# A change to a kernel

A Trainium2 kernel in raw Bass. Each change is traced through the code before it is run; then its result is given, and at the end why.

## The inputs

From the reference program:

~~~python
kernel_name = 'mk_decoder_preln_d2_seqx_r8_0beab3'
~~~

The reference program's inputs, by name, type and shape:

~~~text
x: float32 [4, 256, 256]
ctx_2048: float32 [4, 256, 256]
L0_attn_weight_qkv: float32 [384, 256]
L0_attn_weight_proj: float32 [256, 256]
L0_ffn_w1: float32 [1024, 256]
L0_ffn_w2: float32 [256, 1024]
L1_attn_W_dq: float32 [256, 64]
L1_attn_W_uq: float32 [64, 256]
L1_attn_q_ln_g: float32 [64]
L1_attn_q_ln_b: float32 [64]
L1_attn_W_dkv: float32 [256, 64]
L1_attn_W_ukv: float32 [64, 512]
L1_attn_kv_ln_g: float32 [64]
L1_attn_kv_ln_b: float32 [64]
L1_attn_W_o: float32 [256, 256]
L1_xattn_Wq: float32 [256, 256]
L1_xattn_bq: float32 [256]
L1_xattn_Wkv: float32 [256, 512]
L1_xattn_bkv: float32 [512]
L1_xattn_Wp: float32 [256, 256]
L1_xattn_bp: float32 [256]
L1_ffn_w_cls: float32 [64, 256]
L1_ffn_bias: float32 [64]
L1_ffn_w_gate_up: float32 [32, 256, 256]
L1_ffn_w_down: float32 [32, 128, 256]
~~~

## The kernel

This version passes the check below. Parts that the changes do not touch are left out, as marked.

~~~python
import concourse.bass as bass
from concourse import mybir
from contextlib import ExitStack
F32 = mybir.dt.float32
BF16 = mybir.dt.bfloat16
I16 = mybir.dt.int16
F16 = mybir.dt.float16
U32 = mybir.dt.uint32
ALU = mybir.AluOpType
ACT = mybir.ActivationFunctionType
AX = mybir.AxisListType
P = 128
NB, SEQ, D = 4, 256, 256
NT = NB * SEQ // P
KD = D // P
H, HD = 16, 16
FF = 1024
KF = FF // P
LOW = 64
NE, NROUTE, TOPK, CAP = 32, 64, 8, 128
DUMP = NB * SEQ
ROWS = DUMP + CAP
WS, EG = 16, 8
YB, LAG5 = 6, 6
LIST_AT = [0, 0, 0, 8]
EARLY = 6
STEPS_B = 36
ROWLEAD = 7
COMBINE = (4, 9, 14, 19, 24, 29, 30, 31)
SCATTER = [e for e in range(NE) if e not in COMBINE]
ROW = D + NE
ROUND = 12582912.0
INT_AS_F16 = 2.0 ** 24
NEG = -1.0e30
LN255 = 5.541263545158426
EPS = 1e-5
PARITY_ORDER = [0, 2, 4, 6, 1, 3, 5, 7]
IN_ORDER = list(range(NT))
def decoder_kernel(nc, x_in, ctx_in, ctxT_in, wqkvT_in, wprojT_in, w1T_in, w2T_in, wdq_in, wuq_in, qg_in, qb_in,
                   wdkv_in, wukv_in, kvg_in, kvb_in, woT_in, wq_in, bq_in, wkv_in, bkv_in, wp_in, bp_in,
                   wclsT_in, rbias_in, wgu_in, wdown_in, out):
    es = ExitStack()
    with es:
        def sb(name, shape, dt=F32):
            return es.enter_context(nc.sbuf_tensor(name, shape, dt))
        def sem(name):
            return es.enter_context(nc.semaphore(name))
        x_rows = nc.dram_tensor("x_rows", [ROWS, ROW], F32, kind="Internal").ap()
        sums = [nc.dram_tensor(f"sums{i}", [ROWS, D], F32, kind="Internal").ap() for i in range(2)]
        ps = es.enter_context(nc.psum_tensor("ps", [P, 8, 512], F32))
        X = sb("X", [P, NT, D])
        XN = sb("XN", [P, NT, D])
        XT = sb("XT", [P, KD, NT * P])
        AT = sb("AT", [P, NT, D])
        stats = sb("stats", [P, NT, 6])
        mv = sb("mv", [P, NT, 2])
        veps = sb("veps", [P, NT])
        rstd = sb("rstd", [P, NT])
        neghalf = sb("neghalf", [P, 16])
        roundc = sb("roundc", [P, 2])
        identf = sb("identf", [P, P])
        identb = sb("identb", [P, P], BF16)
        causal = sb("causal", [P, P], BF16)
        kone = sb("kone", [P, 4])
        onesf = sb("onesf", [P, P])
        zeros = sb("zeros", [P, 4 * D])
        table = sb("table", [P, 3])
        ctx_sb = sb("ctx_sb", [P, NT, D])
        big = sb("big", [P, 4096])
        ctxT = big[:, 0:2048].rearrange("p (k c) -> p k c", k=KD)
        w1t = big[:, 2048:3072].bitcast(BF16).rearrange("p (k c) -> p k c", k=KD)
        w2t = big[:, 3072:4096].bitcast(BF16).rearrange("p (k c) -> p k c", k=KF)
        KT5 = big[:, :].bitcast(BF16).rearrange("p (h c) -> p h c", h=H // 2)
        wqkvT = sb("wqkvT", [P, KD, 384])
        wprojT = sb("wprojT", [P, KD, D])
        wdown2 = sb("wdown2", [P, KD, 2 * LOW])
        wupq = sb("wupq", [P, 4, 4, 32])
        wupk = sb("wupk", [P, 4, 4, 32])
        wuv = sb("wuv", [P, D])
        lng = sb("lng", [P, 1])
        lnb = sb("lnb", [P, 1])
        woT4 = sb("woT4", [P, 4, D])
        wq5 = sb("wq5", [P, KD, D])
        wkv5 = sb("wkv5", [P, KD, 2 * D])
        wp5 = sb("wp5", [P, KD, D])
        wclsT = sb("wclsT", [P, KD, NROUTE])
        bqr = sb("bqr", [P, D])
        bkvr = sb("bkvr", [P, 2 * D])
        bpr = sb("bpr", [P, D])
        rbias = sb("rbias", [P, NROUTE])
        A = sb("A", [P, 16384])
        qkv = A[:, 0:3072].rearrange("p (t c) -> p t c", t=NT)
        prod = [A[:, 3072 + 2560 * j:3072 + 2560 * (j + 1)].rearrange("p (s c) -> p s c", s=10) for j in range(2)]
        w1stage = A[:, 8192:10240].rearrange("p (k c) -> p k c", k=KD)
        w2stage = A[:, 10240:12288].rearrange("p (k c) -> p k c", k=KF)
        QT4 = A[:, 0:4096].rearrange("p (g c) -> p g c", g=4)
        KT4 = A[:, 4096:8192].rearrange("p (g c) -> p g c", g=4)
        V4 = A[:, 8192:12288].rearrange("p (t h c) -> p t h c", t=NT, h=H)
        E4 = [A[:, 12288 + 1536 * i:13824 + 1536 * i].rearrange("p (r c) -> p r c", r=4) for i in range(2)]
        E4.append(XT[:, :, :].rearrange("p k c -> p (k c)")[:, 0:1536].rearrange("p (r c) -> p r c", r=4))
        OQ4 = XT[:, :, :].rearrange("p k c -> p (k c)")[:, 1536:2048].rearrange("p (i n c) -> p i n c", i=2, c=32)
        ON4 = A[:, 15360:15872].rearrange("p (i n c) -> p i n c", i=2, c=32)
        r4 = sb("r4", [P, 2, 8])
        MM4 = AT[:, 0:4, :].rearrange("p t c -> p (t c)").rearrange("p (t c) -> p t c", t=NT)
        CN = A[:, 15360:16384].rearrange("p (t c) -> p t c", t=NT)
        CNT = XN[:, 0:4, :].rearrange("p t c -> p (t c)")
        XTs = A[:, 15872:16384].rearrange("p (s k c) -> p s k c", s=2, k=KD)
        QT5 = ctx_sb[:, :, :].rearrange("p t c -> p (t c)").bitcast(BF16).rearrange("p (s j e c) -> p s j e c", s=2, j=H // 2, e=2)
        Y5 = A[:, 4096:4096 + 512 * YB].bitcast(I16).rearrange("p (b c) -> p b c", b=YB)
        PT5 = A[:, 8192:8192 + 512 * YB].bitcast(I16).rearrange("p (b k c) -> p b k c", b=YB, k=8)
        PT5h = A[:, 8192:8192 + 512 * YB].bitcast(F16).rearrange("p (b k c) -> p b k c", b=YB, k=8)
        WG = A[:, 0:512 * WS].rearrange("p (s k c) -> p s k c", s=WS, k=KD)
        WD = A[:, 8192:8192 + 256 * WS].rearrange("p (s c) -> p s c", s=WS)
        XE = A[:, 12288:12288 + 8 * ROW].rearrange("p (s c) -> p s c", s=8)
        XET = A[:, 14592:15104].rearrange("p (s k c) -> p s k c", s=2, k=KD)
        SG = AT[:, 0, :].rearrange("p (s c) -> p s c", s=2)
        HE = AT[:, 1, :].rearrange("p (s c) -> p s c", s=2)
        YE = A[:, 15104:16128].rearrange("p (s c) -> p s c", s=4)
        SUM = A[:, 0:2 * NT * D].rearrange("p (a t c) -> p a t c", a=2, t=NT)
        big16 = big[:, :].bitcast(F16)
        token6 = big16[:, 0:DUMP]
        HOT = big[:, 512:1536].bitcast(BF16).rearrange("p (i t) -> p i t", i=2)
        YP = big[:, 1536:2304].bitcast(BF16).rearrange("p (i a c) -> p i a c", i=2, a=3)
        REST = big[:, 2304:2304 + D]
        slotf = big[:, 2560:2560 + NE]
        SC = sb("SC", [P, 8, 4, H])
        mx1 = sb("mx1", [P, 8, H])
        rs1 = sb("rs1", [P, 8, H])
        E2 = A[:, 4352:5376].rearrange("p (i e c) -> p i e c", i=2, e=2)
        nm2 = sb("nm2", [P, 2, 2])
        b2 = sb("b2", [P, 2, 2])
        sum2 = sb("sum2", [P, 2, 2])
        r2 = sb("r2", [P, 2, 2])
        wsum = sb("wsum", [P, 2])
        wmean = sb("wmean", [P, 2])
        wrec = sb("wrec", [P, 2])
        w127 = sb("w127", [P, 2])
        am3 = sb("am3", [P, NT])
        qs3 = sb("qs3", [P, NT])
        dq3 = sb("dq3", [P, NT])
        QX = sb("QX", [P, NT, D], BF16)
        QXT = A[:, 4096:4352].bitcast(BF16).rearrange("p (s k c) -> p s k c", s=2, k=KD)
        G3 = A[:, 0:2048].rearrange("p (s c) -> p s c", s=2)
        am3b = sb("am3b", [P, NT])
        qs3b = sb("qs3b", [P, NT])
        dq3b = sb("dq3b", [P, NT])
        QH = A[:, 2048:3072].bitcast(BF16).rearrange("p (s c) -> p s c", s=2)
        QHT = A[:, 3072:4096].bitcast(BF16).rearrange("p (s k c) -> p s k c", s=2, k=KF)
        st4 = sb("st4", [P, 2 * NT, 6])
        mv4 = sb("mv4", [P, 2 * NT, 2])
        ve4 = sb("ve4", [P, 2 * NT])
        rs4 = sb("rs4", [P, 2 * NT])
        KV = sb("KV", [P, NT, 2 * D])
# ... lines 154 to 165 left out
        VI = sb("VI", [P, NT, D], F16)
# ... lines 167 to 199 left out
        names = """x_loaded w0_loaded ctx_loaded w_loaded w1_loaded w2_loaded low_loaded rows_ready
# ... lines 201 to 208 left out
            k5T_loaded wo_psum xo_ready xbias_ready x4T_psum x4T_ready q5pad_ready q5_psum uq5_ready q5_step q5i_ready q5T_loaded
            s5_psum max5_ready bias5_ready exp5_ready p5V_done r5_ready o5_ready at5T_psum at5T_ready wp_psum xp_ready x5T_psum x5T_ready lg_ready
            lg_psum step6 exp6_ready router_ready pos6_psum const6_ready onehot_ready grid_psum diag_ready list_psum list_step list_ready
            xeT_psum xeT_ready gu_psum silu_ready he_ready ye_psum ye_ready part_step comb_psum sums_added out_stored""".split()
        S = {n: sem(n) for n in names}
# ... lines 214 to 219 left out
        def row(ap):
            return ap.partition_broadcast(P)
        G4 = NB * 4
        SETS4 = (4, 6, 0)
        SUB_READY, P_READY = 10, 13
        SLOTS4 = [("o", u) for u in range(5)] + [("wo", 1)] + [("o", u) for u in range(5, 8)] + [("xT", 1)] + [("o", 8), ("o", 9), ("q5", 1)] + [("o", u) for u in range(10, G4)]
        def bank4(kind, u):
            return 2 + SLOTS4.index((kind, u)) % 2
        def wait_bank4(eng, kind, u):
            i = SLOTS4.index((kind, u))
            if i >= 2:
                before, w = SLOTS4[i - 2]
                eng.wait_ge(S[{"o": "oq4_ready", "wo": "xo_ready", "xT": "x4T_ready", "q5": "uq5_ready"}[before]], w + 1)
        U5 = H * NT
        LN_ORDER = [("q", 0), ("q", 1)]
        for q in range(NT + 1):
            LN_ORDER += [("q", q + 2)] * (q + 2 < NT) + [("r", q - 1)] * (q >= 1)
        def ln(kind, t):
            return LN_ORDER.index((kind, t)) + 1
        def at_unit(n, h):
            q, rest = (n - LAG5) // H, (n - LAG5) % H
            return q if n >= LAG5 and rest == h else None
        AT_H, WO_H, WP_H, X4_H, Q5_H, X5_H, LG_H = 2, 4, 6, 8, 10, 12, 14
        SIDE5 = []
# ... lines 244 to 247 left out
        SIDE_READ = {"at": "at5T_ready", "wp": "xp_ready", "wo": "xo_ready", "x5": "x5T_ready", "x4": "x4T_ready", "lg": "lg_ready", "q5": "uq5_ready"}
        def wait_side_read(eng, i):
            if 0 <= i < len(SIDE5):
                kind, t = SIDE5[i]
                eng.wait_ge(S[SIDE_READ[kind]], t + 1)
        def ye_count(e):
            return e + 1 + sum(c <= e for c in COMBINE)
        def wait_scattered(eng, e):
            j = SCATTER.index(e)
            eng.wait_ge(ye_added[j % 2], 16 * (j // 2 + 1))
        def wait_pos(eng, semaphore, count):
            if not isinstance(count, int) or count > 0:
                eng.wait_ge(semaphore, count)
        def qkv_heads(t, lo, n):
            return qkv[:, t, :].rearrange("p (g c) -> p g c", g=4)[:, :, lo:lo + n]
        def score_products(eng, e, j, done, queries=range(4)):
            for iq in queries:
                eng.wait_ge(S["qkv_ready"], 2 * iq + j + 1)
                for ik in range(iq + 1):
                    q = qkv_heads(2 * iq + j, 0, 64).rearrange("p g (r d) -> p g r d", d=HD)
                    k = qkv_heads(2 * ik + j, 64, HD).unsqueeze(2).to_broadcast([P, 4, 4, HD])
                    o = prod[j][:, iq * (iq + 1) // 2 + ik, :].rearrange("p (g r d) -> p g r d", g=4, d=HD)
                    e.tensor_tensor(o, q, k, ALU.mult).then_inc(done, 1)
        def value_products(eng, e, j, done):
            for iq in range(4):
                for ik in range(iq + 1):
                    w = SC[:, j * 4 + iq, ik, :].rearrange("p (g r) -> p g r", g=4).unsqueeze(3).to_broadcast([P, 4, 4, HD])
                    vv = qkv_heads(2 * ik + j, 80, HD).unsqueeze(2).to_broadcast([P, 4, 4, HD])
                    o = prod[j][:, iq * (iq + 1) // 2 + ik, :].rearrange("p (g r d) -> p g r d", g=4, d=HD)
                    e.tensor_tensor(o, vv, w, ALU.mult).then_inc(done, 1)
        @block.sync
        def _(sp):
# ... lines 280 to 308 left out
            def load_weights(e):
                sp.dma_start(WG[:, e % WS, :, :], wgu_in[e, :, :].rearrange("(k p) c -> p k c", p=P)).then_inc(wg_loaded[e % 4], 16)
                sp.dma_start(WD[:, e % WS, :], wdown_in[e, :, :]).then_inc(wg_loaded[e % 4], 16)
# ... lines 312 to 316 left out
            def query_T(t):
                sp.wait_ge(S["q5i_ready"], t + 1)
                if t >= 2:
                    sp.wait_ge(S["q5pad_ready"], 2 * (t - 1))
                sp.dma_start_transpose(QR5[:, t % 2, :, :], kpart_rows[:, t, :]).then_inc(S["q5T_loaded"], 16)
            def store_rows(t):
                sp.wait_ge(S["xn_ready"], 4 * NT + ln("r", t))
                sp.dma_start(x_rows[t * P:(t + 1) * P, 0:D], XN[:, t, :]).then_inc(S["rows_ready"], 16)
            query_T(0)
            query_T(1)
            for n in range(U5):
                sp.wait_ge(S["exp5_ready"], n + 1)
                if n >= YB:
# ... lines 330 to 335 left out
                if q is not None and q + 2 < NT:
                    query_T(q + 2)
            sp.wait_ge(S["p5V_done"], U5)
            for e in range(4):
                load_weights(e)
# ... lines 341 to 360 left out
        def _(pool):
# ... lines 362 to 390 left out
            def norm_rstd(n):
                for s in range(2):
                    tiles = slice(s, NT, 2) if n == 1 else slice(4 * s, 4 * s + 4)
                    pool.wait_ge(S["aggr_ready"], n * NT + 4 * (s + 1))
                    g.tensor_scalar(veps[:, tiles], mv[:, tiles, 1], EPS, None, ALU.add).then_inc(S["rstd_e"], 1)
                    pool.wait_ge(S["rstd_e"], 2 * n + s + 1)
                    g.tensor_tensor(rstd[:, tiles], veps[:, tiles], neghalf[:, 0:4], ALU.pow).then_inc(S["rstd_ready"], 1)
# ... lines 398 to 443 left out
            for t in range(NT):
                g.tensor_tensor(KV[:, t, D:2 * D], KV[:, t, D:2 * D], rv, ALU.mult).then_inc(S["vint_ready"], 1)
                pool.wait_ge(S["vint_ready"], 2 * t + 1)
                g.tensor_scalar(VI[:, t, :], KV[:, t, D:2 * D], ROUND, -ROUND, ALU.add, ALU.add).then_inc(S["vint_ready"], 1)
            pool.wait_ge(S["out2_psum"], NB)
            g.memset(ctx_sb[:, :, :], 0.0).then_inc(S["pads_ready"], 1)
            def ln_rstd(kind, lo, hi):
                first = ln(kind, lo)
                pool.wait_ge(S["aggr_ready"], 4 * NT + first + hi - lo - 1)
                g.tensor_scalar(veps[:, lo:hi], mv[:, lo:hi, 1], EPS, None, ALU.add).then_inc(S["rstd_e"], hi - lo)
                pool.wait_ge(S["rstd_e"], 8 + NT + first + hi - lo - 1)
                g.tensor_tensor(rstd[:, lo:hi], veps[:, lo:hi], neghalf[:, 0:hi - lo], ALU.pow).then_inc(S["rstd_ready"], hi - lo)
            def ln_apply(kind, t):
                pool.wait_ge(S["rstd_ready"], 8 + ln(kind, t))
                g.tensor_scalar(XN[:, t, :], X[:, t, :], mv[:, t, 0:1], rstd[:, t:t + 1], ALU.subtract, ALU.mult).then_inc(S["xn_ready"], 1)
            def add_bp(t):
                pool.wait_ge(S["xn_ready"], 4 * NT + ln("q", t))
                g.tensor_tensor(X[:, t, :], X[:, t, :], bpr[:, :], ALU.add).then_inc(S["xbias_ready"], 1)
# ... lines 462 to 470 left out
            for q in range(NT + 1):
# ... lines 472 to 486 left out
                if q + 2 < NT:
# ... lines 488 to 497 left out
                    g.tensor_copy(kpart[:, t, :, 1:3, :], kpart[:, t, :, 0:1, :].to_broadcast([P, H, 2, HD])).then_inc(S["q5i_ready"], 1)
            pool.wait_ge(S["s5_psum"], U5)
            g.iota(token6, pattern=[[1, DUMP]], base=0, channel_multiplier=0, allow_small_or_imprecise_dtypes=True).then_inc(S["const6_ready"], 1)
            def gather(e):
                if e % EG == 0:
                    pool.wait_ge(S["list_ready"], 2 * (e // EG + 1))
                if e >= 8:
                    pool.wait_ge(S["ye_ready"], ye_count(e - 8))
                g.indirect_dma_start(out=XE[:, e % 8, :], out_offset=None, in_=x_rows,
                                     in_offset=bass.IndirectOffsetOnAxis(ap=slot_token[:, e:e + 1], axis=0),
                                     bounds_check=ROWS - 1, oob_is_err=True).then_inc(xe_loaded[e % 8], 16)
            def scatter(e):
                j = SCATTER.index(e)
                pool.wait_ge(S["ye_ready"], ye_count(e))
                if j >= 2:
                    wait_scattered(pool, SCATTER[j - 2])
                g.indirect_dma_start(out=sums[j % 2], out_offset=bass.IndirectOffsetOnAxis(ap=slot_token[:, e:e + 1], axis=0),
                                     in_=YE[:, e % 4, :], in_offset=None, bounds_check=ROWS - 1,
                                     oob_is_err=True, compute_op=ALU.add).then_inc(ye_added[j % 2], 16)
# ... lines 517 to 525 left out
        def _(act):
            a = nc.scalar
            def copy_T(m, s, t):
                act.wait_ge(S["tp_psum"], m * NT + s + 1)
                a.activation(XT[:, :, t * P:(t + 1) * P], ps[:, s % 2, 0:D].rearrange("p (k c) -> p k c", k=KD), ACT.Copy).then_inc(S["tp_ready"], 1)
# ... lines 531 to 585 left out
            for t in range(NT):
                act.wait_ge(S["v4_psum"], t + 1)
                a.activation(V4[:, t, :, 0:HD], ps[:, 2 + t % 2, 0:D].rearrange("p (h c) -> p h c", h=H), ACT.Copy).then_inc(S["v4_ready"], 1)
            def route_exp(lo, hi, count):
                act.wait_ge(S["step6"], count)
                a.activation(L6[:, lo:hi, :], L6[:, lo:hi, :], ACT.Exp).then_inc(S["exp6_ready"], 1)
            def side_copy(slot, bank, lo, done):
                a.activation(XTs[:, slot, :, :], ps[:, bank, lo:lo + D].rearrange("p (k c) -> p k c", k=KD), ACT.Copy).then_inc(S[done], 1)
            for n in range(2 * G4):
# ... lines 595 to 599 left out
                if n == 19:
                    act.wait_ge(S["x4T_psum"], 2)
                    for t in range(2):
                        side_copy(t, bank4("xT", 1), t * D, "x4T_ready")
            for n in range(U5 + LAG5 + H):
                q = (n - LAG5) // H
                bank = 6 + (q + 1) % 2
                if n == U5:
                    route_exp(0, EARLY, 2)
                if at_unit(n, AT_H) is not None and q >= 1:
                    act.wait_ge(S["at5T_psum"], q)
                    if q >= 2:
                        act.wait_ge(S["lg_psum"], q - 1)
                    else:
                        act.wait_ge(S["q5_psum"], 1)
                    side_copy(0, bank, 0, "at5T_ready")
# ... lines 616 to 626 left out
                if at_unit(n, LG_H) is not None and q >= 1:
                    act.wait_ge(S["lg_psum"], q)
                    a.activation(LG5[:, q - 1, :], ps[:, bank, D:D + NROUTE], ACT.Copy).then_inc(S["lg_ready"], 1)
                if n < U5:
                    h, q = n % H, n // H
                    act.wait_ge(S["bias5_ready"], n + 1)
# ... lines 633 to 667 left out
        def _(pe):
            T = nc.tensor
            pe.wait_ge(S["const_ready"], 17)
            def to_T(m, s, src, ready, count):
                c = m * NT + s + 1
                pe.wait_ge(ready, count)
                if c > 2:
                    pe.wait_ge(S["tp_ready"], c - 2)
                for k in range(KD):
                    last = T.transpose(ps[:, s % 2, k * P:(k + 1) * P], src[:, k * P:(k + 1) * P], identf[:, :])
                last.then_inc(S["tp_psum"], 1)
            def project(m, s, t, bank, w, n, done, free, free_count):
                pe.wait_ge(S["tp_ready"], m * NT + s + 1)
                if free is not None and free_count > 0:
                    pe.wait_ge(free, free_count)
                for k in range(KD):
                    last = T.matmul(ps[:, bank, 0:n], XT[:, k, t * P:(t + 1) * P], w[:, k, 0:n], start=(k == 0), stop=(k == KD - 1))
                last.then_inc(done, 1)
# ... lines 686 to 752 left out
                    pe.wait_ge(S["qhT_ready"], u + 1)
                    if u >= 1:
                        pe.wait_ge(S["x_ready"], 2 * NT + u)
                    for k in range(KF):
                        last = T.matmul(ps[:, 7, 0:D], QHT[:, u % 2, k, :], w2t[:, k, :], start=(k == 0), stop=(k == KF - 1))
                    last.then_inc(S["out3_psum"], 1)
            pe.wait_ge(S["low_loaded"], 16 * 9)
            for s in range(NT + 1):
                if s < NT:
                    to_T(2, s, XN[:, s, :], S["xn_ready"], 3 * NT + s + 1)
                if s >= 1:
                    project(2, s - 1, s - 1, 2 + (s - 1) % 4, wdown2, 2 * LOW, S["low_psum"], S["cn_ready"], 2 * (s - 4))
            for s in range(NT):
                pe.wait_ge(S["cn_ready"], 2 * (s + 1))
                if s >= 2:
                    pe.wait_ge(S["cnT_ready"], s - 1)
                T.transpose(ps[:, s % 2, 0:P], CN[:, s, :], identf[:, :]).then_inc(S["cnT_psum"], 1)
            pe.wait_ge(S["cnT_ready"], NT)
            for j in range(8):
                half, g = j // 4, j % 4
                cols = slice(half * 512, (half + 1) * 512)
                if j >= 3:
                    pe.wait_ge(S["upq_ready"], j - 2)
                    pe.wait_ge(S["upk_ready"], j - 2)
                bank = 2 + 2 * (j % 3)
                T.matmul(ps[:, bank, :], wupq[0:LOW, g, :, :].rearrange("p r c -> p (r c)"), CNT[0:LOW, cols], start=True, stop=True).then_inc(S["upq_psum"], 1)
                T.matmul(ps[:, bank + 1, :], wupk[LOW:P, g, :, :].rearrange("p r c -> p (r c)"), CNT[LOW:P, cols], start=True, stop=True).then_inc(S["upk_psum"], 1)
            pe.wait_ge(S["vmax_ready"], 1)
            for k in range(KD):
                last = T.transpose(ps[:, 0, k * P:(k + 1) * P], vmax[:, k * P:(k + 1) * P], identf[:, :])
            last.then_inc(S["vstat_psum"], 1)
            pe.wait_ge(S["vscale_ready"], 4)
            for a in range(2):
                for k in range(KD):
                    last = T.matmul(ps[:, 1, (a * KD + k) * P:(a * KD + k + 1) * P], svb[:, a * KD + k, :], identf[:, :], start=True, stop=True)
            last.then_inc(S["vstat_psum"], 1)
            for t in range(NT):
                if t == 0:
                    pe.wait_ge(S["upq_ready"], 7)
                    pe.wait_ge(S["upk_ready"], 7)
                if t >= 2:
                    pe.wait_ge(S["v4_ready"], t - 1)
                T.matmul(ps[:, 2 + t % 2, 0:D], CNT[LOW:P, t * P:(t + 1) * P], wuv[LOW:P, :], start=True, stop=True).then_inc(S["v4_psum"], 1)
            def heads4(buf, g, b, lo, hi):
                return [buf[32 * r:32 * r + 32, g, b * SEQ + lo:b * SEQ + hi] for r in range(4)]
            pe.wait_ge(S["upq_ready"], 8)
            pe.wait_ge(S["upk_ready"], 8)
            pe.wait_ge(S["v4_ready"], NT)
            pe.wait_ge(S["pads_ready"], 8)
            pe.wait_ge(S["vrow_ready"], 1)
            for i in range(G4):
                b, g = i // 4, i % 4
                base = 4 * (i % 2)
                if i >= 2:
                    pe.wait_ge(S["max4_ready"], 2 * (i - 1))
                q0, q1, k0, k01 = heads4(QT4, g, b, 0, P), heads4(QT4, g, b, P, SEQ), heads4(KT4, g, b, 0, P), heads4(KT4, g, b, 0, SEQ)
                for r in range(4):
                    T.matmul(ps[:, base + r, SEQ:2 * SEQ], identb[:, :], causal[:, :].unsqueeze(1).to_broadcast([P, 2, P]), start=True, stop=True)
                for r in range(4):
                    T.matmul(ps[:, base + r, P:P + SEQ], q1[r], k01[r], start=False, stop=True, skip_group_check=True)
                for r in range(4):
                    last = T.matmul(ps[:, base + r, P + SEQ:2 * SEQ], q0[r], k0[r], start=False, stop=True, skip_group_check=True)
                last.then_inc(S["s4_psum"], 1)
            for b in range(NB):
                pe.wait_ge(S["max4_ready"], 2 * (G4 - 1) if b < NB - 1 else 2 * G4)
                for t in range(2):
                    last = T.transpose(ps[:, b, t * P:(t + 1) * P], MM4[:, 2 * b + t, :], identf[:, :])
                last.then_inc(S["m4T_psum"], 1)
            def out_proj(t, bank, lo):
                for g in range(4):
                    last = T.matmul(ps[:, bank, lo:lo + D], QT4[:, g, t * P:(t + 1) * P], woT4[:, g, :], start=(g == 0), stop=(g == 3))
                last.then_inc(S["wo_psum"], 1)
            def side_T(source, bank, lo, done):
                for k in range(KD):
                    last = T.transpose(ps[:, bank, lo + k * P:lo + (k + 1) * P], source[:, k * P:(k + 1) * P], identf[:, :])
                last.then_inc(S[done], 1)
            def side_project(slot, w, cols, bank, lo, done, bias=None):
                if bias is not None:
                    T.matmul(ps[:, bank, lo:lo + cols], onesf[0:1, :], bias[0:1, :], start=True, stop=False)
                for k in range(KD):
                    last = T.matmul(ps[:, bank, lo:lo + cols], XTs[:, slot, k, :], w[:, k, 0:cols], start=(k == 0 and bias is None), stop=(k == KD - 1))
                last.then_inc(S[done], 1)
            pe.wait_ge(S["w_loaded"], 16 * 10)
            for i in range(G4 + 2):
                if i < G4:
                    b, g = i // 4, i % 4
                    pe.wait_ge(S["qm4_ready"], max(b + 1, min(i + 1, 2)))
                    if i >= 1:
                        pe.wait_ge(S["exp4_ready"], 2 * i - 1)
                    q01, q1, k0, k1 = heads4(QT4, g, b, 0, SEQ), heads4(QT4, g, b, P, SEQ), heads4(KT4, g, b, 0, P), heads4(KT4, g, b, P, SEQ)
                    for r in range(4):
                        T.matmul(ps[:, SETS4[(2 * i + r // 2) % 3] + r % 2, P:P + SEQ], k0[r], q01[r], start=True, stop=True)
                    for r in range(4):
                        last = T.matmul(ps[:, SETS4[(2 * i + r // 2) % 3] + r % 2, 0:P], k1[r], q1[r], start=True, stop=True)
                        if r % 2 == 1:
                            last.then_inc(S["s4T_psum"], 1)
                if i >= 2:
                    u = i - 2
                    b, g = u // 4, u % 4
                    e = E4[u % 3]
                    bank = bank4("o", u)
                    pe.wait_ge(S["mask4_ready"], 2 * u + 2)
                    if u < 2:
                        pe.wait_ge(S["qm4_ready"], 3 + u)
                    wait_bank4(pe, "o", u)
                    for r in range(4):
                        T.matmul(ps[32 * r:32 * r + 32, bank, 0:SEQ], V4[:, 2 * b, 4 * g + r, :], e[:, r, P:P + SEQ], start=True, stop=False)
                    for r in range(4):
                        last = T.matmul(ps[32 * r:32 * r + 32, bank, P:SEQ], V4[:, 2 * b + 1, 4 * g + r, :], e[:, r, 0:P], start=False, stop=True)
                    last.then_inc(S["o4_psum"], 1)
                    if u == 4:
                        wait_bank4(pe, "wo", 1)
                        pe.wait_ge(S["on4_ready"], 4)
                        for t in range(2):
                            out_proj(t, bank4("wo", 1), t * D)
                    if u == 7:
                        wait_bank4(pe, "xT", 1)
                        for t in range(2):
                            pe.wait_ge(S["xn_ready"], 4 * NT + ln("q", t))
                            side_T(XN[:, t, :], bank4("xT", 1), t * D, "x4T_psum")
                    if u == 9:
                        wait_bank4(pe, "q5", 1)
                        for t in range(2):
                            pe.wait_ge(S["x4T_ready"], t + 1)
                            side_project(t, wq5, D, bank4("q5", 1), t * D, "q5_psum")
            def early_positions():
                pe.wait_ge(S["router_ready"], 1)
                T.matmul(ps[:, 3, 0:EARLY * NE], lower[:, :], mr6[:, 0:EARLY, :].rearrange("p t e -> p (t e)"), start=True, stop=False)
                for t in range(EARLY - 1):
                    later = EARLY - 1 - t
                    T.matmul(ps[:, 3, (t + 1) * NE:EARLY * NE], onesb[:, :], mr6[:, t:t + 1, :].to_broadcast([P, later, NE]), start=False, stop=(t == EARLY - 2))
                for t in range(EARLY):
                    last = T.matmul(ps[:, 3, EARLY * NE:NT * NE], onesb[:, :], mr6[:, t:t + 1, :].to_broadcast([P, NT - EARLY, NE]), start=(t == 0), stop=False)
                last.then_inc(S["pos6_psum"], 1)
            pe.wait_ge(S["oq4_ready"], G4)
            pe.wait_ge(S["uq5_ready"], 2)
            pe.wait_ge(S["k5T_loaded"], 16 * NT)
            pe.wait_ge(S["vint_ready"], 2 * NT)
            side = 0
            for n in range(U5 + LAG5 + H):
                before = side
                if n < U5:
                    h, q = n % H, n // H
                    if h == 0:
                        pe.wait_ge(S["q5pad_ready"], 2 * max(q + 1, 2))
                    if n >= 3:
                        pe.wait_ge(S["exp5_ready"], n - 2)
                    for c in range(2):
                        done = T.matmul(ps[:, 2 * (n % 3) + c, :], QT5[:, q % 2, h // 2, h % 2, :], KT5[:, h // 2, c * 512:(c + 1) * 512], start=True, stop=True)
                    done.then_inc(S["s5_psum"], 1)
                if LAG5 <= n < U5 + LAG5:
                    m = n - LAG5
                    h, q = m % H, m // H
                    pe.wait_ge(p5T_loaded[m % YB], 16 * (m // YB + 1))
                    if h == 0:
                        wait_pos(pe, S["o5_ready"], q - 1)
                        wait_side_read(pe, side - 1)
                    for k in range(8):
                        done = T.matmul(ps[:, 6 + q % 2, h * HD:(h + 1) * HD], PT5h[:, m % YB, k, :], VI[:, k, h * HD:(h + 1) * HD], start=(k == 0), stop=(k == 7))
                    done.then_inc(S["p5V_done"], 1)
                q = (n - LAG5) // H
                bank = 6 + (q + 1) % 2
                if at_unit(n, 0) is not None and q == NT:
                    early_positions()
                if at_unit(n, AT_H) is not None and q >= 1:
                    wait_side_read(pe, side - 1)
                    pe.wait_ge(S["o5_ready"], q)
                    side_T(AT[:, q - 1, :], bank, 0, "at5T_psum")
                    side += 1
                if at_unit(n, WO_H) is not None and q + 2 < NT:
                    wait_side_read(pe, side - 1)
                    wait_pos(pe, S["o5_ready"], q)
                    pe.wait_ge(S["on4_ready"], 4 * ((q + 2) // 2 + 1))
                    out_proj(q + 2, bank, 0)
                    side += 1
                if at_unit(n, WP_H) is not None and q >= 1:
                    wait_side_read(pe, side - 1)
                    pe.wait_ge(S["vscale_ready"], 6)
                    side_project(0, wp5, D, bank, D, "wp_psum")
                    side += 1
                if at_unit(n, X4_H) is not None and q + 2 < NT:
                    wait_side_read(pe, side - 1)
                    pe.wait_ge(S["xn_ready"], 4 * NT + ln("q", q + 2))
                    side_T(XN[:, q + 2, :], bank, 0, "x4T_psum")
                    side += 1
                if at_unit(n, Q5_H) is not None and q + 2 < NT:
                    wait_side_read(pe, side - 1)
                    pe.wait_ge(S["x4T_ready"], q + 3)
                    side_project(1, wq5, D, bank, 0, "q5_psum", bqr)
                    side += 1
                if at_unit(n, X5_H) is not None and q >= 1:
                    wait_side_read(pe, side - 1)
                    pe.wait_ge(S["xn_ready"], 4 * NT + ln("r", q - 1))
                    side_T(XN[:, q - 1, :], bank, D, "x5T_psum")
                    side += 1
                if at_unit(n, LG_H) is not None and q >= 1:
                    wait_side_read(pe, side - 1)
                    pe.wait_ge(S["x5T_ready"], q)
                    side_project(0, wclsT, NROUTE, bank, D, "lg_psum")
                    side += 1
                if side == before and n < U5:
                    for c in range(2):
                        T.matmul(ps[:, 6 + q % 2, D:2 * D], identb[:, :], KT5[:, 0, 0:D], start=True, stop=True)
            pe.wait_ge(S["router_ready"], 3)
            T.matmul(ps[:, 3, EARLY * NE:NT * NE], lower[:, :], mr6[:, EARLY:NT, :].rearrange("p t e -> p (t e)"), start=False, stop=False)
            for t in range(EARLY, NT - 1):
                later = NT - 1 - t
                last = T.matmul(ps[:, 3, (t + 1) * NE:NT * NE], onesb[:, :], mr6[:, t:t + 1, :].to_broadcast([P, later, NE]), start=False, stop=(t == NT - 2))
            last.then_inc(S["pos6_psum"], 1)
            def list_grid(n):
                pe.wait_ge(S["onehot_ready"], 2 * n + 4)
                if n >= 1:
                    pe.wait_ge(S["list_ready"], 2 * n)
                for t in range(NT):
                    last = T.matmul(ps[:, 3, 256 + n * 64:320 + n * 64], HI6[:, n, t, :, :].rearrange("p e c -> p (e c)"), VL6[:, n, t, :, :].rearrange("p e c -> p (e c)"), start=(t == 0), stop=(t == NT - 1))
                last.then_inc(S["grid_psum"], 1)
            def list_spread(n):
                pe.wait_ge(S["diag_ready"], n + 1)
                T.matmul(ps[:, 3, n * 64:(n + 1) * 64], spread6[:, :], diag6[:, n % 2, :, :].rearrange("p e c -> p (e c)"), start=True, stop=True).then_inc(S["list_psum"], 1)
            pe.wait_ge(S["const6_ready"], 4)
            for n in range(2):
                list_grid(n)
                list_spread(n)
            def combine(i, c):
                if c == 0:
                    pe.wait_ge(S["part_step"], 4 * (i + 1))
                for t in range(2 * c, 2 * c + 2):
                    for a in range(3):
                        done = T.matmul(ps[:, 4 + c, (t % 2) * D:(t % 2 + 1) * D], HOT[:, i % 2, t * P:(t + 1) * P], YP[:, i % 2, a, :],
                                        start=(i == 0 and a == 0 and t % 2 == 0), stop=(i == len(COMBINE) - 1 and a == 2), skip_group_check=True)
                done.then_inc(S["comb_psum"], 1)
            for s in range(NE + 2):
                for i, e in enumerate(COMBINE):
                    if e + 4 <= s < e + 8:
                        combine(i, s - e - 4)
                if s < NE:
                    pe.wait_ge(xe_loaded[s % 8], 16 * (s // 8 + 1))
                    if s >= 1:
                        pe.wait_ge(S["xeT_ready"], s)
                    for k in range(KD):
                        last = T.transpose(ps[:, 0, k * P:(k + 1) * P], XE[:, s % 8, k * P:(k + 1) * P], identf[:, :])
                    last.then_inc(S["xeT_psum"], 1)
                if 1 <= s <= NE:
                    e = s - 1
                    pe.wait_ge(wg_loaded[e % 4], 32 * (e // 4 + 1))
                    pe.wait_ge(S["xeT_ready"], e + 1)
                    if e >= 1:
                        pe.wait_ge(S["he_ready"], e)
                    for f in range(2):
                        for k in range(KD):
                            last = T.matmul(ps[:, 1, f * P:(f + 1) * P], WG[:, e % WS, k, f * P:(f + 1) * P], XET[:, e % 2, k, :], start=(k == 0), stop=(k == KD - 1))
                    last.then_inc(S["gu_psum"], 1)
                if s >= 2:
                    e = s - 2
                    pe.wait_ge(S["he_ready"], e + 1)
                    if e >= 1:
                        pe.wait_ge(S["ye_ready"], ye_count(e - 1))
                    T.matmul(ps[:, 2, 0:D], HE[:, e % 2, :], WD[:, e % WS, :], start=True, stop=True).then_inc(S["ye_psum"], 1)
                for n in range(2, NE // EG):
                    if s == LIST_AT[n] + 3:
                        list_grid(n)
                    if s == LIST_AT[n] + 6:
                        list_spread(n)
            for i, e in enumerate(COMBINE):
                for c in range(min(4, max(0, NE + 2 - e - 4)), 4):
                    combine(i, c)
        @block.vector
        def _(dve):
            v = nc.vector
            dve.wait_ge(S["const_ready"], 17)
            def norm_stats(n, s, count):
                order = PARITY_ORDER if n == 1 else IN_ORDER
                if s < NT:
                    if n == 0:
                        dve.wait_ge(S["x_loaded"], 16)
                    else:
                        dve.wait_ge(S["x_ready"], count + s + 1)
                    v.bn_stats(stats[:, order[s], :], X[:, order[s], :]).then_inc(S["stats_ready"], 1)
                if s >= 1:
                    dve.wait_ge(S["stats_ready"], n * NT + s)
                    v.bn_aggr(mv[:, order[s - 1], :], stats[:, order[s - 1], :]).then_inc(S["aggr_ready"], 1)
            def norm(n):
                order = PARITY_ORDER if n == 1 else IN_ORDER
                for s in range(NT):
                    t = order[s]
                    dve.wait_ge(S["rstd_ready"], 2 * n + s // 4 + 1)
                    v.tensor_scalar(XN[:, t, :], X[:, t, :], mv[:, t, 0:1], rstd[:, t:t + 1], ALU.subtract, ALU.mult).then_inc(S["xn_ready"], 1)
            def residual(s, t, bank, done, count):
                dve.wait_ge(done, count)
                v.tensor_tensor(X[:, t, :], X[:, t, :], ps[:, bank, 0:D], ALU.add).then_inc(S["x_ready"], 1)
            v.tensor_reduce(same6[:, :], identf[:, :].rearrange("p (e c) -> p e c", e=8), AX.X, ALU.add).then_inc(S["const6_ready"], 1)
            v.tensor_reduce(low6[:, :], identf[:, :].rearrange("p (h c) -> p c h", c=8), AX.X, ALU.add).then_inc(S["const6_ready"], 1)
            v.tensor_reduce(high6[:, :], identf[:, :].rearrange("p (e c) -> p c e", e=8), AX.X, ALU.add).then_inc(S["const6_ready"], 1)
            dve.wait_ge(S["const6_ready"], 3)
            v.tensor_copy(spread6[:, :].rearrange("p (h c) -> p h c", h=16), high6[:, :].unsqueeze(2).to_broadcast([P, 16, 8])).then_inc(S["const6_ready"], 1)
            for s in range(NT + 1):
                norm_stats(0, s, 0)
            norm(0)
            score_products(dve, v, 0, S["prod0_ready"], range(0, 2))
            dve.wait_ge(S["w1_loaded"], 16)
            v.tensor_reduce(wsum[:, 0:1], w1stage.rearrange("p k c -> p (k c)"), AX.X, ALU.add, apply_absolute_value=True).then_inc(S["wabs_ready"], 1)
            score_products(dve, v, 0, S["prod0_ready"], range(2, 3))
            dve.wait_ge(S["w2_loaded"], 16)
            v.tensor_reduce(wsum[:, 1:2], w2stage.rearrange("p k c -> p (k c)"), AX.X, ALU.add, apply_absolute_value=True).then_inc(S["wabs_ready"], 1)
            score_products(dve, v, 0, S["prod0_ready"], range(3, 4))
            for j in range(2):
                for iq in range(4):
                    off = iq * (iq + 1) // 2
                    dve.wait_ge(S[f"prod{j}_ready"], off + iq + 1)
                    v.tensor_reduce(SC[:, j * 4 + iq, 0:iq + 1, :], prod[j][:, off:off + iq + 1, :].rearrange("p s (h d) -> p (s h) d", d=HD),
                                    AX.X, ALU.add).then_inc(S["step1"], 1)
            dve.wait_ge(S["step1"], 8)
            v.tensor_reduce(mx1[:, :, :], SC[:, :, :, :].rearrange("p a k h -> p a h k"), AX.X, ALU.max).then_inc(S["step1"], 1)
            dve.wait_ge(S["step1"], 9)
            v.tensor_tensor(SC[:, :, :, :], SC[:, :, :, :], mx1[:, :, :].unsqueeze(2).to_broadcast([P, 8, 4, H]), ALU.subtract).then_inc(S["step1"], 1)
            dve.wait_ge(S["wtot_psum"], 1)
            v.tensor_scalar(wmean[:, :], ps[:, 6, 0:2], 1.0 / (FF * D), EPS, ALU.mult, ALU.max).then_inc(S["wscale_ready"], 1)
            dve.wait_ge(S["wscale_ready"], 1)
            v.reciprocal(wrec[:, :], wmean[:, :]).then_inc(S["wscale_ready"], 1)
            v.tensor_scalar(w127[:, :], wmean[:, :], 1.0 / 127, None, ALU.mult).then_inc(S["wscale_ready"], 1)
            dve.wait_ge(S["exp1_ready"], 1)
            v.tensor_reduce(rs1[:, :, :], SC[:, :, :, :].rearrange("p a k h -> p a h k"), AX.X, ALU.add).then_inc(S["step1"], 1)
            dve.wait_ge(S["step1"], 11)
            v.reciprocal(rs1[:, :, :], rs1[:, :, :]).then_inc(S["step1"], 1)
            dve.wait_ge(S["step1"], 12)
            v.tensor_tensor(SC[:, :, :, :], SC[:, :, :, :], rs1[:, :, :].unsqueeze(2).to_broadcast([P, 8, 4, H]), ALU.mult).then_inc(S["step1"], 1)
            dve.wait_ge(S["step1"], 13)
            value_products(dve, v, 0, S["prod0_ready"])
            for j in range(2):
                for iq in range(4):
                    off = iq * (iq + 1) // 2
                    dve.wait_ge(S[f"prod{j}_ready"], 10 + off + iq + 1)
                    v.tensor_reduce(AT[:, 2 * iq + j, :], prod[j][:, off:off + iq + 1, :].rearrange("p s c -> p c s"),
                                    AX.X, ALU.add).then_inc(S["at_ready"], 1)
            for s in range(NT + 2):
                if s < NT:
                    residual(s, PARITY_ORDER[s], 2 + s % 2, S["proj_psum"], s + 1)
                if s >= 1:
                    norm_stats(1, s - 1, 0)
            norm(1)
            for s in range(NB + 2):
                if s < NB:
                    dve.wait_ge(S["s2_psum"], s + 1)
                    v.tensor_reduce(nm2[:, s % 2, :], ps[:, 2 + s % 2, :].rearrange("p (e c) -> p e c", e=2), AX.X, ALU.max, negate=True).then_inc(S["nm2_ready"], 1)
                    dve.wait_ge(S["nm2_ready"], s + 1)
                    v.tensor_scalar(b2[:, s % 2, :], nm2[:, s % 2, :], 1.0 / 16, None, ALU.mult).then_inc(S["bias2_ready"], 1)
                if 1 <= s <= NB:
                    i = s - 1
                    dve.wait_ge(S["exp2_ready"], 2 * (i + 1))
# ... lines 1102 to 1209 left out
            def side_residual(t, bank, lo, psum, done):
                dve.wait_ge(S[psum], t + 1)
                v.tensor_tensor(X[:, t, :], X[:, t, :], ps[:, bank, lo:lo + D], ALU.add).then_inc(S[done], 1)
            def side_stats(kind, t, done, count):
                dve.wait_ge(S[done], count)
                v.bn_stats(stats[:, t, :], X[:, t, :]).then_inc(S["stats_ready"], 1)
                dve.wait_ge(S["stats_ready"], 4 * NT + ln(kind, t))
                v.bn_aggr(mv[:, t, :], stats[:, t, :]).then_inc(S["aggr_ready"], 1)
            def side_norm(kind, t):
                dve.wait_ge(S["rstd_ready"], 8 + ln(kind, t))
                v.tensor_scalar(XN[:, t, :], X[:, t, :], mv[:, t, 0:1], rstd[:, t:t + 1], ALU.subtract, ALU.mult).then_inc(S["xn_ready"], 1)
            def queries_in(t, bank, lo):
                dve.wait_ge(S["q5_psum"], t + 1)
                v.tensor_tensor(AT[:, t, :], ps[:, bank, lo:lo + D], bqr[:, :], ALU.add).then_inc(S["uq5_ready"], 1)
            def query_scales(lo, hi, first):
                dve.wait_ge(S["uq5_ready"], hi)
                heads = AT[:, lo:hi, :].rearrange("p t (h d) -> p (t h) d", d=HD)
                s5 = sq5[:, lo:hi, :].rearrange("p t h -> p (t h)")
                r5q = rq5[:, lo:hi, :].rearrange("p t h -> p (t h)")
                v.tensor_reduce(s5, heads, AX.X, ALU.max, apply_absolute_value=True).then_inc(S["q5_step"], 1)
                dve.wait_ge(S["q5_step"], first + 1)
                v.tensor_scalar(s5, s5, 1.0 / 127, 4e-8, ALU.mult, ALU.max).then_inc(S["q5_step"], 1)
                dve.wait_ge(S["q5_step"], first + 2)
                v.reciprocal(r5q, s5).then_inc(S["q5_step"], 1)
# ... lines 1234 to 1278 left out
            def step(inst, last=True):
                inst.then_inc(S["step6"], 1)
                c6[0] += 1
                if last:
                    dve.wait_ge(S["step6"], c6[0])
            def per_tile(a, lo, hi, n):
                return a[:, lo:hi].unsqueeze(2).to_broadcast([P, hi - lo, n])
            def route_scores(lo, hi, k):
                lg, x6 = LG5[:, lo:hi, :], L6[:, lo:hi, :]
                step(v.tensor_reduce(s6[:, 0, lo:hi], lg, AX.X, ALU.max))
                step(v.tensor_tensor(x6, lg, per_tile(s6[:, 0, :], lo, hi, NROUTE), ALU.subtract))
                assert c6[0] == (2, STEPS_B)[k - 1]
                dve.wait_ge(S["exp6_ready"], k)
                step(v.tensor_reduce(s6[:, 1, lo:hi], x6, AX.X, ALU.add))
                step(v.reciprocal(s6[:, 1, lo:hi], s6[:, 1, lo:hi]))
                step(v.tensor_tensor(x6, x6, per_tile(s6[:, 1, :], lo, hi, NROUTE), ALU.mult))
                step(v.tensor_tensor(BI6[:, lo:hi, :], x6, rbias[:, :].unsqueeze(1).to_broadcast([P, hi - lo, NROUTE]), ALU.add))
            def route_top(lo, hi):
                for t in range(lo, hi):
                    step(v.max(top6[:, t, :], BI6[:, t, :]), t == hi - 1)
                for t in range(lo, hi):
                    step(v.match_replace(RP6[:, t, :], top6[:, t, :], BI6[:, t, :], NEG), t == hi - 1)
            def route_masked(lo, hi):
                step(v.tensor_tensor(mr6[:, lo:hi, :], BI6[:, lo:hi, 0:NE], RP6[:, lo:hi, 0:NE], ALU.not_equal))
                dve.sem_inc(S["router_ready"], 1)
                x6 = L6[:, lo:hi, :]
                step(v.tensor_tensor(MK6[:, lo:hi, :], BI6[:, lo:hi, :], RP6[:, lo:hi, :], ALU.not_equal))
                step(v.tensor_tensor(x6, x6, MK6[:, lo:hi, :], ALU.mult))
                step(v.tensor_reduce(s6[:, 2, lo:hi], x6, AX.X, ALU.add), False)
                step(v.tensor_reduce(s6[:, 3, lo:hi], L6[:, lo:hi, NE:NROUTE], AX.X, ALU.add), False)
                step(v.tensor_scalar(pos6[:, lo:hi, :], mr6[:, lo:hi, :], -4096.0, 4096.0, ALU.mult, ALU.add))
            def route_weights(lo, hi):
                total, zero, scale = s6[:, 2, lo:hi], s6[:, 3, lo:hi], s6[:, 4, lo:hi]
                step(v.tensor_scalar(total, total, 1e-20, None, ALU.add))
                step(v.reciprocal(total, total))
                step(v.tensor_scalar(total, total, 1.5, None, ALU.mult))
                step(v.tensor_tensor(zero, total, zero, ALU.mult))
                step(v.scalar_tensor_tensor(scale, zero, 1.0, total, ALU.add, ALU.mult))
                v.tensor_tensor(L6[:, lo:hi, 0:NE], L6[:, lo:hi, 0:NE], per_tile(s6[:, 4, :], lo, hi, NE), ALU.mult).then_inc(S["router_ready"], 1)
            def route_digits(lo, hi, k):
                dve.wait_ge(S["pos6_psum"], k)
                pos = ps[:, 3, lo * NE:hi * NE].rearrange("p (t e) -> p t e", e=NE)
                p6, w6, h6 = pos6[:, lo:hi, :], wr6[:, lo:hi, :], hi6[:, lo:hi, :]
                step(v.tensor_tensor(p6, p6, pos, ALU.add))
                step(v.tensor_scalar(w6, p6, 0.125, -0.4375, ALU.mult, ALU.add))
                step(v.tensor_scalar(h6, w6, ROUND, -ROUND, ALU.add, ALU.add))
                step(v.scalar_tensor_tensor(lo6[:, lo:hi, :], h6, -8.0, p6, ALU.mult, ALU.add), False)
                step(v.tensor_tensor(val6[:, lo:hi, :], per_tile(tok6[:, :], lo, hi, NE), p6, ALU.subtract))
            def onehots(n, lo, hi, count):
                experts = slice(EG * n, EG * n + EG)
                spread = lambda a, c: a[:, lo:hi, experts].unsqueeze(3).to_broadcast([P, hi - lo, EG, c])
                digits = lambda c: iota6[:, 0:c].unsqueeze(1).unsqueeze(1).to_broadcast([P, hi - lo, EG, c])
                v.tensor_tensor(LO6[:, n, lo:hi, :, :], digits(8), spread(lo6, 8), ALU.is_equal).then_inc(S["list_step"], 1)
                v.tensor_tensor(HI6[:, n, lo:hi, :, :], digits(16), spread(hi6, 16), ALU.is_equal).then_inc(S["onehot_ready"], 1)
                dve.wait_ge(S["list_step"], count)
                v.tensor_tensor(VL6[:, n, lo:hi, :, :], LO6[:, n, lo:hi, :, :], spread(val6, 8), ALU.mult).then_inc(S["onehot_ready"], 1)
            def list_diagonal(n):
                dve.wait_ge(S["grid_psum"], n + 1)
                grid = ps[:, 3, 256 + n * 64:320 + n * 64].rearrange("p (e c) -> p e c", e=EG)
                v.tensor_tensor(diag6[:, n % 2, :, :], grid, same6[:, :].unsqueeze(2).to_broadcast([P, EG, 8]), ALU.mult).then_inc(S["diag_ready"], 1)
            def tokens(n):
                dve.wait_ge(S["list_psum"], n + 1)
                found = ps[:, 3, n * 64:(n + 1) * 64].rearrange("p (e c) -> p e c", e=EG)
                v.tensor_tensor(pick6[:, n % 2, :, :], found, low6[:, :].unsqueeze(1).to_broadcast([P, EG, 8]), ALU.mult).then_inc(S["list_step"], 1)
                dve.wait_ge(S["list_step"], 3 * n + 3)
                v.tensor_reduce(list6[:, n % 2, :], pick6[:, n % 2, :, :], AX.X, ALU.add).then_inc(S["list_step"], 1)
                dve.wait_ge(S["list_step"], 3 * n + 4)
                v.tensor_scalar(slot_token[:, EG * n:EG * n + EG], list6[:, n % 2, :], slot6[:, 0:1], None, ALU.add).then_inc(S["list_ready"], 1)
                v.tensor_scalar(slotf[:, EG * n:EG * n + EG], list6[:, n % 2, :], slot6[:, 0:1], None, ALU.add).then_inc(S["list_ready"], 1)
            for n in range(U5 + LAG5 + H):
                if n < U5:
                    h, q = n % H, n // H
                    dve.wait_ge(S["s5_psum"], n + 1)
# ... lines 1352 to 1357 left out
                    v.tensor_scalar(b5[:, n % 4:n % 4 + 1], nm5[:, n % 4:n % 4 + 1], sq5[:, q, h:h + 1], LN255, ALU.mult, ALU.add).then_inc(S["bias5_ready"], 1)
                q = (n - LAG5) // H
                bank = 6 + (q + 1) % 2
                if n == U5:
                    dve.wait_ge(S["lg_ready"], EARLY)
                    route_scores(0, EARLY, 1)
                    route_top(0, EARLY)
# ... lines 1365 to 1384 left out
                if at_unit(n, Q5_H + 1) is not None and q + 2 < NT:
                    query_scales(q + 2, q + 3, 5 + 3 * q)
            dve.wait_ge(S["lg_ready"], NT)
            route_scores(EARLY, NT, 2)
            route_top(EARLY, NT)
# ... lines 1390 to 1441 left out
_ARGS = [("x", None), ("ctx_2048", None), ("ctx_2048", (2, 0, 1)), ("L0_attn_weight_qkv", (1, 0)), ("L0_attn_weight_proj", (1, 0)),
# ... lines 1443 to 1447 left out
def kernel(**inputs):
# ... lines 1449 to 1453 left out
    for i, (name, order) in enumerate(_ARGS):
# ... lines 1455 to 1461 left out
        args.append(nc.dram_tensor(f"in_{i}", a.shape, mybir.dt.from_np(a.dtype), kind="ExternalInput").ap())
    out = nc.dram_tensor("out_0", (NB, SEQ, D), F32, kind="ExternalOutput").ap()
# ... lines 1464 to 1467 left out
~~~

## The check

Each version is built for the chip and then run in the instruction-level simulator with its race detector on. The run must end, and the outputs must be finite and agree with the reference within bounds. A version can fail by a data race, a semaphore race, a deadlock, NaN or inf, wrong values, a read of memory that it has not written, or a refusal by the build. The simulator fills memory that was never written with NaN and refuses most reads of bytes that still belong to an earlier tile.

## Change 1, to the kernel above

~~~diff
--- before.py
+++ after.py
@@ -23,6 +23,7 @@
 WS, EG = 16, 8
 YB, LAG5 = 6, 6
 LIST_AT = [0, 0, 0, 8]
+WARM5 = {2: 1, 6: 10, 12: 1}
 EARLY = 6
 STEPS_B = 36
 ROWLEAD = 7
@@ -875,6 +876,9 @@
                         for t in range(2):
                             pe.wait_ge(S["x4T_ready"], t + 1)
                             side_project(t, wq5, D, bank4("q5", 1), t * D, "q5_psum")
+            def keep_warm(count):
+                for _ in range(count):
+                    T.matmul(ps[:, 6, :], VI[:, 0, 0:P], VI[:, 0:2, :].rearrange("p t c -> p (t c)"), start=True, stop=True)
             def early_positions():
                 pe.wait_ge(S["router_ready"], 1)
                 T.matmul(ps[:, 3, 0:EARLY * NE], lower[:, :], mr6[:, 0:EARLY, :].rearrange("p t e -> p (t e)"), start=True, stop=False)
@@ -950,9 +954,14 @@
                     pe.wait_ge(S["x5T_ready"], q)
                     side_project(0, wclsT, NROUTE, bank, D, "lg_psum")
                     side += 1
-                if side == before and n < U5:
-                    for c in range(2):
+                if n >= U5 + LAG5:
+                    if n == U5 + LAG5:
+                        pe.wait_ge(S["lg_ready"], NT - 1)
+                    keep_warm(WARM5.get(n - U5 - LAG5, 0))
+                elif side == before:
+                    for c in range(2 if n < U5 else 4):
                         T.matmul(ps[:, 6 + q % 2, D:2 * D], identb[:, :], KT5[:, 0, 0:D], start=True, stop=True)
+            keep_warm(14)
             pe.wait_ge(S["router_ready"], 3)
             T.matmul(ps[:, 3, EARLY * NE:NT * NE], lower[:, :], mr6[:, EARLY:NT, :].rearrange("p t e -> p (t e)"), start=False, stop=False)
             for t in range(EARLY, NT - 1):
@@ -971,8 +980,11 @@
                 T.matmul(ps[:, 3, n * 64:(n + 1) * 64], spread6[:, :], diag6[:, n % 2, :, :].rearrange("p e c -> p (e c)"), start=True, stop=True).then_inc(S["list_psum"], 1)
             pe.wait_ge(S["const6_ready"], 4)
             for n in range(2):
+                keep_warm(4)
                 list_grid(n)
+                keep_warm(1)
                 list_spread(n)
+            keep_warm(8)
             def combine(i, c):
                 if c == 0:
                     pe.wait_ge(S["part_step"], 4 * (i + 1))
~~~

### Trace

1. The diff, hunk by hunk.
- Hunk 1: constant `WARM5 = {2: 1, 6: 10, 12: 1}`.
- Hunk 2: `keep_warm(count)`, PE matmuls writing `ps[:, 6, :]`, with stationary `VI[:, 0, 0:P]` and moving `VI[:, 0:2, :]`, no semaphore.
- Hunk 3: in the PE loop over n, trips n >= U5+LAG5 call `keep_warm`, with a wait on `lg_ready` >= 7 at the first. The old filler matmul now also runs for U5 <= n < U5+LAG5, four times per trip. It writes `ps[:, 6 + q % 2, D:2*D]` and reads `identb` and `KT5[:, 0, 0:D]`. `keep_warm(14)` follows the loop.
- Hunk 4: `keep_warm` calls of 4, 1 and 8 around `list_grid` and `list_spread`.

2. Numbers. NT = 1024/128 = 8, U5 = 16*8 = 128, LAG5 = 6, and the loop runs n = 0..149. The old filler ran for n <= 127. The new filler also covers n = 128..133, and `keep_warm` covers n = 134..149.

3. Are the `keep_warm` operands legal? `VI` is F16 [128, 8, 256]. The stationary is 128x128 F16 and the moving operand is 512 contiguous F16 columns. The output is 512 fp32, one whole bank, which is the limit the Trainium skill page "PSUM — Partial Sum Buffer" gives for a matmul. `VI` is written by Pool in `g.tensor_scalar(VI[:, t, :], ...)`, and `pe.wait_ge(S["vint_ready"], 2 * NT)` stands before the loop, so the bytes exist before the first read.

4. Which trips run the extended filler? For n = 128..133, n-6 = 122..127, so q = 7 and rest = 10..15. The side bank is 6 + 8%2 = 6, and the filler bank is 6 + 7%2 = 7.
- n=128, rest 10 = Q5_H: needs q+2 < 8, false, so side is unchanged and four fillers run.
- n=129, rest 11: four fillers.
- n=130, rest 12 = X5_H with q >= 1: side work, no filler.
- n=131: four fillers.
- n=132, rest 14 = LG_H: side work.
- n=133: four fillers.

5. What do those fillers read? `KT5 = big[:, :].bitcast(BF16)` viewed with h = 8 gives 8192 bf16 per partition, 1024 per h. `KT5[:, 0, 0:D]` is bf16 elements 0..255, which is bytes 0..511 of `big`. `token6 = big16[:, 0:DUMP]` is 1024 F16, bytes 0..2047 of `big`. The two ranges overlap in bytes 0..511.

6. Who writes `token6`, and what orders the write? Pool runs `pool.wait_ge(S["s5_psum"], U5)` and then `g.iota(token6, ...).then_inc(S["const6_ready"], 1)`. `s5_psum` reaches 128 at `done.then_inc(S["s5_psum"], 1)` in trip n=127. That wait covers KT5 reads up to the score matmuls of n=127.

7. What did the old code do at the edge? At n=127, n-6 = 121 and rest = 9, with no side work, so the old filler issued two matmuls reading bytes 0..511 after the `s5_psum` increment of that same trip. The passing code therefore already has a KT5 read later than the increment the iota waits on, and this has to be resolved before step 6 counts.

8. Resolving it. The iota follows Pool's loop over q in range(NT + 1), lines 472 to 497, which are left out. The old n=127 filler can be ordered before the iota only through a Pool wait that depends on a PE increment later than it. The helpers show the candidates: `ln_rstd("r", ...)` waits on `aggr_ready`, which DVE raises after `side_stats`, which follows `side_residual` on `wp_psum`. By `LN_ORDER`, the q=8 trip handles ("r", 7). The `wp_psum` count for t=7 is 8, raised by `side_project(0, wp5, ...)` at q=8, rest 6, which is n = 6+128+6 = 140. PE waits at X5_H, n=146, on `xn_ready` at `ln("r", 7)`, which needs `rstd_ready` at 8+ln("r",7). `ln_rstd` raises that count on Pool.

9. Following the chain. Pool's loop has NT+1 trips, matching `LN_ORDER`, and precedes the iota in program order. Its last `ln_rstd("r", 7, 8)` waits on aggr, then stats, then `xp_ready`, then `wp_psum` 8 at n=140. The Trainium skill page "TensorE: Matmul & The Clock Gate" states that matmuls complete in program order, so every filler up to n=133 has finished by then. The calls are unseen, but the old n=127 filler shows that an order later than n=127 exists. If only ("r", 6) were covered, its `wp_psum` 7 comes at n=124, too early even for the old filler. The next available link is n=140, which also covers n=133. The suspicion of step 6 closes on that chain.

10. Bank 7 under the fillers at n=128..133. The P·V matmuls for q=7 write `ps[:, 7, h*16:(h+1)*16]` with `start=(k == 0)`, and each group of eight completes inside its trip before the filler. The filler's start clears bits only and writes columns 256..511, so finished heads keep their data. The last earlier reader of bank 7 is side work of q=6, covered by `wait_side_read(pe, side - 1)` and `o5_ready` at n=118.

11. Does a filler collide with DVE's read of the q=7 result? At n=133, m=127 raises `p5V_done` to 128, and the four fillers then write bank 7 columns 256..511. In the old code rest 15 has no side work either, so for q <= 6 (n = 21, 37, ..., 117) two fillers followed the last P·V group on that same bank. The DVE read that raises `o5_ready` is in left-out lines. Its wait may be keyed to `s5_psum` of the following trip: `dve.wait_ge(S["s5_psum"], n + 1)` opens each DVE trip with n < U5.

12. Testing that. For q=0 the last group is at n=21. A DVE read placed at trip n=22 first waits `s5_psum` >= 23, raised by PE in trip 22, after the fillers of trip 21. That orders the old case. For q=7 the read falls at n=134, where `n < U5` is false and no `s5_psum` wait exists. The remaining orders are `p5V_done` >= 128, raised before the fillers, or `route_digits` on `pos6_psum` 1 from n=134, whose placement is left out. PE at n=136 waits `o5_ready` 8 and gives DVE nothing in between except `pos6_psum`. The old condition `n < U5` excluded exactly this trip. The PSUM page of the Trainium skill states that two engines on one bank and quadrant collide even on disjoint columns.

13. Bank 6 under `keep_warm`. At q=8 the side bank is 7. Bank 6's last side user is `lg_psum` 7 at n=132, read by ACT into `LG5` with `lg_ready` 7, which the new wait covers. Bank 6's P·V result of q=6 was read before `o5_ready` 7 at n=120. `lg_ready` 7 needs only `lg_psum` 7, so no cycle forms. Later, `combine` writes bank 4+c, so bank 6 at c=2, first at s=10 with start=True, after every `keep_warm`.

14. Weighing. The KT5 overlap closes through `wp_psum` 8, and bank 6 is closed by `lg_ready`. The open fault is the four fillers at n=133 writing bank 7 after `p5V_done` reaches 128, while DVE reads the q=7 result from bank 7. No printed line orders the two, and the wait that served earlier tiles is gone there. The forecast is a PSUM bank race, with a pass possible if the left-out DVE lines add an order.

Verdict before the run: it fails with a data race (chance of passing: 42 in 100).

### Result

The version failed with a data race.

~~~text
PsumBankConflict: PSUM bank conflict (core 0): DVE READ(ps) and the earlier PE WRITE(ps) both use PSUM bank 7, partitions 0-31, and nothing orders them: the earlier instruction is PE instruction #2405 and engine DVE is only synchronized with PE instructions through #2401.
Prior Instruction I-5597 :  PE Matmult out=[dt.float32@ps_set+3840:[[4096, 128], [1, 256]]] in=[dt.bfloat16@big_set:[[8192, 128], [1, 256]], dt.bfloat16@identb_set:[[128, 128], [1, 128]]] start_tensor_calc=True stop_tensor_calc=True tile_size=(128, 128) tile_position=(0, 0) 
Current Instruction I-8077 : DVE TensorTensor wait:S[r5_ready]>=8 out=[dt.float32@AT_set+1792:[[2048, 128], [1, 256]]] in=[dt.float32@ps_set+3584:[[4096, 128], [1, 256]], dt.float32@r5_set:[[16, 128], [1, 16], [0, 16]]] op=AluOpType.mult  update:S[o5_ready]++1
~~~

## Trying a fix

Step 12 found it: #2405 is the last of trip 133's four fillers, on bank 7 columns 256-511; `r5_ready` 8 carries DVE only through #2401, the final P·V matmul. Skipping that trip's fillers suffices; trips 128, 129 and 131 issue theirs before #2401.

~~~diff
--- before.py
+++ after.py
@@ -959,5 +959,5 @@
                         pe.wait_ge(S["lg_ready"], NT - 1)
                     keep_warm(WARM5.get(n - U5 - LAG5, 0))
-                elif side == before:
+                elif side == before and n < U5 + LAG5 - 1:
                     for c in range(2 if n < U5 else 4):
                         T.matmul(ps[:, 6 + q % 2, D:2 * D], identb[:, :], KT5[:, 0, 0:D], start=True, stop=True)
~~~

With trip 133 excluded, no PE write to bank 7 lies between the last P·V matmul and the DVE read, and the next one, at n=136, waits for `o5_ready` 8. No count changes. The remaining risk is a second fault this one hid: a left-out view over `VI`, or the iota over `KT5` bytes, whose order after trip 131 is likely but rests partly on left-out lines. Chance of passing: 83 in 100.

The patched version passed the check.

The run confirms the cure: trip 133's four fillers are gone, so `p5V_done` 128 now comes after every filler on bank 7. It gives up those four of the sixteen matmuls that the change added through this branch. The twelve at n = 128, 129 and 131 and all of the `keep_warm` calls stay. No left-out line gave the check a further fault to report; the patched version was not run on a chip.

## Why change 1 failed

The deciding rule is in the Trainium skill page "PSUM — Partial Sum Buffer": two engines must be ordered per bank and quadrant, even on disjoint columns.

In the passing kernel, `n < U5` kept the fillers out of trip 133. Those of earlier tiles were likely covered by the `s5_psum` wait of the next DVE trip; the code of the DVE read is left out.

On a chip, that page says an overlap raises `PSUM_COLLISION`, and colliding reads mostly return wrong data; whether the two overlap in time is not run.

The trace in hindsight. The forecast was right, and steps 11, 12 and 14 decided it. Two phrases are false. Step 12 says that `n < U5` "excluded exactly this trip", but it excluded n = 128..149. Step 13 says that `lg_ready` 7 "needs only `lg_psum` 7", but ACT, in its program order, first waits at n=128 in `route_exp(0, EARLY, 2)` for `step6` 2, which DVE raises after `lg_ready` 6; no cycle forms all the same, as the patched version ends.

Steps 8, 9, 11 and 12 rested in part on left-out lines. The message settles step 14's doubt: DVE had seen PE only through #2401, so no `pos6_psum` wait precedes the read.

The `token6` suspicion of steps 5 to 9 was closed by inference. The patched version keeps the `KT5` reads at n = 128, 129 and 131 and passes the detector; the reads at n=133 are absent there, so no run tested them to the end. It also keeps the bank 6 writes of step 13.

To carry over. When filler matmuls are extended into a loop's tail trips, find the last PE increment that the bank's reader waits on, directly or through other engines, and check that every later filler write to that bank, in a quadrant that the read touches, is ordered after the read. A per-trip wait that ordered earlier tiles may no longer run in the tail.
